# A change to a kernel

A Trainium2 kernel in Tile for eight cores. Each change is traced through the code before it is run; then its result is given, and at the end why.

## The inputs

From the reference program:

~~~python
kernel_name = 'mk_conv_seq_d2_conv_nchw64_1021e3'
~~~

The reference program's inputs, by name, type and shape, before any split over the cores:

~~~text
x: bfloat16 [16, 64, 64, 64]
L0_conv_conv_w1: bfloat16 [64, 64, 3, 3]
L0_conv_conv_b1: bfloat16 [64]
L0_conv_conv_w2: bfloat16 [64, 64, 3, 3]
L0_conv_conv_b2: bfloat16 [64]
L0_conv_in_proj_w: bfloat16 [64, 256]
L0_conv_conv1d_w: bfloat16 [128, 1, 4]
L0_conv_conv1d_b: bfloat16 [128]
L0_conv_x_proj_w: bfloat16 [128, 36]
L0_conv_dt_proj_w: bfloat16 [4, 128]
L0_conv_dt_proj_b: bfloat16 [128]
L0_conv_A_log: bfloat16 [128, 16]
L0_conv_D: bfloat16 [128]
L0_conv_out_proj_w: bfloat16 [128, 64]
L1_conv_w_cam: bfloat16 [64, 64]
L1_conv_w_q: bfloat16 [32, 64]
L1_conv_w_k: bfloat16 [32, 64]
L1_conv_w_v: bfloat16 [64, 64]
L1_conv_w_bn: bfloat16 [64, 128]
~~~

## The kernel

This version passes the check below.

~~~python
import concourse.bass as bass
import concourse.tile as tile
from concourse import mybir
from concourse.masks import make_identity
F32 = mybir.dt.float32
BF = mybir.dt.bfloat16
AF = mybir.ActivationFunctionType
ALU = mybir.AluOpType
AX = mybir.AxisListType
T = 1024
NCH = 4
NS = 16
def input_shard_spec():
    return {"x": (("core_a", "core_b", "hbm"), None, None, None)}
def kernel(tc, ins, outs):
    nc = tc.nc
    out = outs[0]
    with tc.sbuf_pool(name="sb", bufs=1) as sb, tc.psum_pool(name="ps", bufs=1) as ps:
        K(tc, nc, ins, out, sb, ps).run()
class Im:
    pass
class InOrder:
    def __init__(self, tc, eng):
        self.tc, self.eng = tc, eng
    def __getattr__(self, name):
        f = getattr(self.eng, name)
        def g(*a, **k):
            return self.tc.keep_in_program_order(f(*a, **k))
        return g
class Engines:
    def __init__(self, tc, nc):
        self.dram_tensor = nc.dram_tensor
        for e in ("tensor", "vector", "scalar", "gpsimd", "sync"):
            setattr(self, e, InOrder(tc, getattr(nc, e)))
class K:
    def __init__(self, tc, nc, ins, out, sb, ps):
        self.tc, self.nc, self.ins, self.out, self.sb, self.ps = tc, Engines(tc, nc), ins, out, sb, ps
        self.raw = nc
        self.pw = {k[8:]: v for k, v in ins.items() if k.startswith("L0_conv_")}
        self.aw = {k[8:]: v for k, v in ins.items() if k.startswith("L1_conv_")}
        self.n = 0
    def t(self, shape, dt, tag, bufs=1):
        self.n += 1
        return self.sb.tile(shape, dt, name=f"{tag}_{self.n}", tag=tag, bufs=bufs)
    def big(self):
        self.n += 1
        return self.ps.tile([128, 1024], F32, name=f"big_{self.n}", tag="big", bufs=2)
    def yb(self):
        self.n += 1
        return self.ps.tile([128, 1024], F32, name=f"y_{self.n}", tag="y", bufs=1)
    def mm(self, shape=(128, 512), dt=F32):
        self.n += 1
        return self.ps.tile(list(shape), dt, name=f"m_{self.n}", tag="m", bufs=1)
    def av(self):
        self.n += 1
        return self.ps.tile([128, 512], F32, name=f"av_{self.n}", tag="av", bufs=1)
    def job(self, pe, evac, eng="v", first=True):
        self.mq[0 if first else 1].append((pe, evac, eng))
    def job_evac(self, eng="va"):
        if self.mp is not None and self.mp[2] in eng:
            ev, x, _ = self.mp
            self.mp = None
            ev(x)
            return True
        return False
    def job_start(self):
        if self.mp is None:
            for q in self.mq:
                if q:
                    pe, ev, e = q.pop(0)
                    self.mp = (ev, pe(), e)
                    return
    def later(self, d, f):
        self.misc.setdefault(self.hs + d, []).append(f)
    def run_misc(self):
        for f in self.misc.pop(self.hs, []):
            f()
        self.job_evac()
    def run(self):
        self.misc, self.hs = {}, 0
        self.hold, self.inflight = False, 0
        self.queue, self.mq, self.mp = [], ([], []), None
        self.t_dve = self.t_act = 0.0
        self.weights()
        self.conv_alloc()
        self.conv_weights(1)
        self.conv1(0, 16, True)
        self.conv1(16, 17, True)
        self.conv_weights(2)
        self.conv2(0, 16, True)
        self.rest_weights()
        im = [self.setup_image(0), self.setup_image(1)]
        self.pre([(im[0], 0)], [])
        steps = [(i, c, k) for i in range(2) for c in range(NCH) for k in range(NS // 2)]
        N = len(steps)
        def at(st, f):
            self.misc.setdefault(2 * st, []).append(f)
        at(-2, lambda: self.conv1(17, 33))
        at(0, lambda: self.conv2(16, 32))
        at(1, lambda: self.conv1(33, 49))
        at(3, lambda: self.pre([(im[0], 1), (im[1], 1)], [(im[0], 1), (im[1], 1), (im[0], 0)]))
        at(5, lambda: self.conv2(32, 48))
        at(6, lambda: self.conv1(49, 64))
        at(7, lambda: self.conv2(48, 64))
        at(9, lambda: self.pre([(im[0], 2), (im[1], 2)], [(im[0], 2), (im[1], 2)]))
        at(13, lambda: self.pre([(im[0], 3), (im[1], 3)], [(im[0], 3), (im[1], 3)]))
        at(17, lambda: self.pre([(im[1], 0)], [(im[1], 0)]))
        self.S = {}
        for s in range(-3, N + 2):
            if s + 3 < N:
                i, c, k = steps[s + 3]
                self.loads(s + 3, im[i], c, k)
            if 0 <= s + 2 < N:
                self.da(s + 2)
            for d in (1, 2):
                if 0 <= s + d < N and (s + d) % 4 == 3 == 2 * d - 1 or 0 <= s + d < N and d == 1 and (s + d) % 4 != 3:
                    self.dbu(s + d)
            for m in range(2):
                self.hs = 2 * s + m
                self.run_misc()
                if 0 <= s < N:
                    self.scan1(s, m)
                    self.fill(3.3, 1.04)
                self.job_start()
            if 0 <= s < N:
                self.hc(s)
            if 2 <= s <= N + 1:
                self.sums(s - 2)
                i, c, k = steps[s - 2]
                if k == NS // 2 - 1:
                    self.later(2, lambda i=i, c=c: self.post(im[i], c))
        while self.misc or self.queue or self.mp or any(self.mq):
            self.hs += 1
            self.run_misc()
            if self.queue:
                self.queue.pop(0)()
            self.job_start()
        self.send(im[0])
        self.send(im[1])
    def fill(self, dve, act):
        self.t_dve += dve
        self.t_act += act
        while self.queue and self.t_act + 0.9 <= self.t_dve:
            self.queue.pop(0)()
            self.t_act += 0.9
            if not self.job_evac("a"):
                self.job_start()
        if not self.queue:
            self.t_act = max(self.t_act, self.t_dve)
    def weights(self):
        nc, t, pw, aw = self.nc, self.t, self.pw, self.aw
        self.xin = t([128, 64, 64], BF, "vT", 2)
        xf = self.ins["x"].rearrange("b c h w -> (b c) h w")
        for r0, r1 in ((0, 18), (18, 34), (34, 64)):
            nc.sync.dma_start(out=self.xin[:, r0:r1, :], in_=xf[:, r0:r1, :])
        self.wb, self.cw, self.cb, self.cbs = [], [], [], []
        for k in (1, 2):
            wb = t([128, 128, 9], BF, "h", 4)
            nc.vector.memset(wb[0:64, 64:128, :], 0.0)
            nc.vector.memset(wb[64:128, 0:64, :], 0.0)
            for im in range(2):
                nc.scalar.dma_start(
                    out=wb[64 * im:64 * im + 64, 64 * im:64 * im + 64, :].rearrange("p a b -> p (a b)"),
                    in_=pw[f"conv_w{k}"].rearrange("o i a b -> o (i a b)"))
            b0 = t([128, 1], BF, f"cb{k}b")
            for im in range(2):
                nc.scalar.dma_start(out=b0[64 * im:64 * im + 64, :], in_=pw[f"conv_b{k}"][:].unsqueeze(1))
            self.wb.append((wb, b0))
        idf = t([128, 128], F32, "idf")
        make_identity(self.raw, idf[:])
        idb = t([128, 128], BF, "idb")
        nc.vector.tensor_copy(idb[:], idf[:])
        self.idf, self.idb = idf, idb
    def conv_weights(self, k):
        nc, t = self.nc, self.t
        wb, b0 = self.wb[k - 1]
        wt = t([128, 9, 128], BF, f"cwt{k}")
        for n0, n1, tag in ((0, 5, "m"), (5, 9, "av")):
            p = self.ps.tile([128, 5, 128], BF, name=f"cwp{k}{n0}", tag=tag, bufs=1)
            for j in range(n0, n1):
                self.nc.tensor.transpose(p[:, j - n0, :], wb[:, :, j], self.idb[:])
            nc.vector.tensor_copy(wt[:, n0:n1, :], p[:, 0:n1 - n0, :])
        b1 = t([128, 1], F32, f"cb{k}f")
        nc.vector.tensor_copy(b1[:], b0[:])
        b2 = t([128, 1], F32, f"cb{k}s")
        nc.vector.tensor_scalar(b2[:], b1[:], 0.01, None, ALU.mult)
        self.cbs.append(b2)
        self.cw.append(wt)
        self.cb.append(b1)
    def rest_weights(self):
        nc, t, pw, aw = self.nc, self.t, self.pw, self.aw
        idf, idb = self.idf, self.idb
        win = t([128, 256], BF, "win")
        for im in range(2):
            nc.sync.dma_start(out=win[64 * im:64 * im + 64, :], in_=pw["in_proj_w"][:, :])
        self.win = win
        c1 = t([128, 128, 4], BF, "c1")
        nc.sync.dma_start(out=c1[:].rearrange("p d j -> p (d j)"),
                            in_=pw["conv1d_w"].rearrange("d a j -> (d a j)").unsqueeze(0).broadcast_to([128, 512]))
        wj = t([128, 4, 128], BF, "wj")
        for j in range(4):
            nc.vector.tensor_tensor(wj[:, j, :], win[:, 0:128], c1[:, :, j], ALU.mult)
        self.wj = wj
        def vec(name, key):
            b0 = t([128, 1], BF, name + "b")
            nc.sync.dma_start(out=b0[:], in_=pw[key][:].unsqueeze(1))
            b1 = t([128, 1], F32, name + "f")
            nc.vector.tensor_copy(b1[:], b0[:])
            return b1
        self.c1b = vec("c1bias", "conv1d_b")
        self.dtb = vec("dtbias", "dt_proj_b")
        Dv = vec("Dv", "D")
        self.diagD = t([128, 128], BF, "diagD")
        nc.vector.tensor_scalar(self.diagD[:], idf[:], Dv[:], None, ALU.mult)
        xp = t([128, 36], BF, "xp")
        nc.sync.dma_start(out=xp[:], in_=pw["x_proj_w"][:, :])
        self.xp = xp
        dtw = t([4, 128], BF, "dtw")
        nc.sync.dma_start(out=dtw[:], in_=pw["dt_proj_w"][:, :])
        p = self.mm((4, 128), BF)
        self.nc.tensor.transpose(p[:], xp[:, 0:4], idb[:])
        xpT = t([4, 128], BF, "xpT")
        nc.vector.tensor_copy(xpT[:], p[:])
        p = self.mm((128, 128))
        self.nc.tensor.matmul(p[:], xpT[:], dtw[:], start=True, stop=True)
        self.wdt = t([128, 128], BF, "wdt")
        nc.vector.tensor_copy(self.wdt[:], p[:])
        al = t([128, NS], BF, "al")
        alv = pw["A_log"].rearrange("(g d) n -> n d g", d=8)
        for n in range(NS):
            nc.sync.dma_start(out=al[8 * n:8 * n + 8, :], in_=alv[n])
        i8 = t([128, 8], F32, "i8")
        nc.vector.tensor_reduce(i8[:], idf[:].rearrange("p (n d) -> p d n", d=8), axis=AX.X, op=ALU.add)
        self.sel = t([128, 4, 32], BF, "sel")
        nc.vector.memset(self.sel[:], 0.0)
        for r in range(4):
            nc.vector.tensor_copy(self.sel[:, r, 8 * r:8 * r + 8], i8[:])
        alf = t([128, NS], F32, "alf")
        nc.vector.tensor_scalar(alf[:], al[:], 85.0, None, ALU.min)
        ae = t([128, NS], F32, "ae")
        self.nc.scalar.activation(ae[:], alf[:], AF.Exp)
        self.A = t([128, NS], F32, "A")
        nc.vector.tensor_scalar(self.A[:], ae[:], -1.0, None, ALU.mult)
        self.wo = t([128, 2, 64], BF, "wo")
        for im in range(2):
            nc.sync.dma_start(out=self.wo[:, im, :], in_=pw["out_proj_w"][:, :])
        wq = t([32, 64], BF, "wq")
        nc.sync.dma_start(out=wq[:], in_=aw["w_q"][:, :])
        wk = t([32, 64], BF, "wk")
        nc.sync.dma_start(out=wk[:], in_=aw["w_k"][:, :])
        p = self.mm((64, 64))
        self.nc.tensor.matmul(p[:], wq[:], wk[:], start=True, stop=True)
        self.gT = t([64, 2, 64], BF, "gT")
        nc.vector.tensor_copy(self.gT[:, 0, :], p[:])
        nc.vector.tensor_copy(self.gT[:, 1, :], p[:])
        ga = t([64, 64], F32, "gabs")
        g1 = t([64, 1], F32, "g1")
        self.nc.scalar.activation(ga[:], p[:], AF.Abs, accum_out=g1[:])
        p = self.mm((64, 64))
        self.nc.tensor.transpose(p[:], ga[:], idf[0:64, 0:64])
        g2 = t([64, 1], F32, "g2")
        nc.vector.tensor_reduce(g2[:], p[:], axis=AX.X, op=ALU.add)
        g3 = t([64, 1], F32, "g3")
        nc.vector.tensor_scalar(g3[:], g1[:], g2[:], 0.5, ALU.add, ALU.mult)
        self.gb = t([64, 128], F32, "gb")
        nc.vector.tensor_copy(self.gb[:], g3[:].to_broadcast([64, 128]))
        wc = t([64, 64], BF, "wc")
        nc.sync.dma_start(out=wc[:], in_=aw["w_cam"][:, :])
        self.wvc = t([64, 128], BF, "wvc")
        p = self.mm((64, 64), BF)
        self.nc.tensor.transpose(p[:], wc[:], idb[0:64, 0:64])
        nc.vector.tensor_copy(self.wvc[:, 64:128], p[:])
        wbn = t([64, 128], BF, "wbn")
        nc.sync.dma_start(out=wbn[:], in_=aw["w_bn"][:, :])
        p = self.mm((128, 64), BF)
        self.nc.tensor.transpose(p[:], wbn[:], idb[0:64, 0:64])
        self.wbnT = t([128, 64], BF, "wbnT")
        nc.vector.tensor_copy(self.wbnT[:], p[:])
        wv = t([128, 64], BF, "wv")
        nc.sync.dma_start(out=wv[64:128, :], in_=aw["w_v"][:, :])
        p = self.mm((64, 64))
        self.nc.tensor.matmul(p[:], wv[64:128, :], self.wbnT[64:128, :], start=True, stop=True)
        nc.vector.tensor_copy(self.wvc[:, 0:64], p[:])
    def conv_alloc(self):
        self.y1 = self.t([128, 64, 64], BF, "vT", 2)
        self.y2 = self.t([128, 64, 64], BF, "xk", 2)
    def conv1(self, r0, r1, first=False):
        self.conv(self.xin, self.y1, 0, r0, r1, first)
    def conv2(self, r0, r1, first=False):
        self.conv(self.y1, self.y2, 1, r0, r1, first)
    def conv(self, src, dst, k, row0, row1, first):
        nc, t = self.nc, self.t
        taps = [(1, 1)] + [(a, b) for a in range(3) for b in range(3) if (a, b) != (1, 1)]
        p = self.big()
        for r0 in range(row0, row1, 8):
            r1 = min(r0 + 8, row1)
            off = 64 * (r0 - row0)
            po = p[:, off:off + 64 * (r1 - r0)].rearrange("p (r w) -> p r w", w=64)
            for q, (dy, dx) in enumerate(taps):
                lo = max(r0, 1 - dy)
                hi = min(r1, 65 - dy)
                wl, wh = max(0, 1 - dx), min(64, 65 - dx)
                self.nc.tensor.matmul(
                    po[:, lo - r0:hi - r0, wl:wh], self.cw[k][:, dy * 3 + dx, :],
                    src[:, lo + dy - 1:hi + dy - 1, wl + dx - 1:wh + dx - 1],
                    start=(q == 0), stop=(q == 8))
        if first:
            self.conv_evac(dst, k, row0, row1, p)
        else:
            self.later(1, lambda: self.conv_evac(dst, k, row0, row1, p))
    def conv_evac(self, dst, k, row0, row1, p):
        nc, t = self.nc, self.t
        n = 64 * (row1 - row0)
        lo_ = t([128, T], F32, "qp", 2)
        self.nc.scalar.activation(lo_[:, 0:n], p[:, 0:n], AF.Identity, bias=self.cbs[k][:], scale=0.01)
        nc.vector.scalar_tensor_tensor(dst[:, row0:row1, :].rearrange("p r w -> p (r w)"), p[:, 0:n],
                                       self.cb[k][:], lo_[:, 0:n], ALU.add, ALU.max)
    def setup_image(self, i):
        t = self.t
        im = Im()
        im.i = i
        im.u, im.zs, im.dr, im.acc = {}, {}, {}, {}
        im.xk = None
        im.carry = t([128, NS], BF, "carry", 2)
        im.xm = im.res = im.mc = None
        im.done = []
        return im
    def pre(self, us_of, zs_of):
        nc, t = self.nc, self.t
        H = (slice(0, 512), slice(512, 1024))
        us = {}
        self.hold = True
        while self.inflight:
            self.queue.pop(0)()
            self.t_act += 0.9
        self.hold = False
        def store(im, name, c, src, rows, eng=nc.scalar):
            d = nc.dram_tensor(f"{name}_{im.i}_{c}", [rows, T], BF)
            eng.dma_start(out=d[:, :], in_=src[:])
            im.dr.setdefault(c, {})[name] = d
        def project(group, w, taps):
            ps = [self.big() for _ in group]
            for q in range(2):
                for n, j in enumerate(taps):
                    for (im, c), p in zip(group, ps):
                        pt = slice(64 * im.i, 64 * im.i + 64)
                        y = self.y2[pt].rearrange("p r w -> p (r w)")
                        s0 = c * T + 512 * q
                        sh = 3 - j
                        lo = max(s0, sh)
                        nc.tensor.matmul(p[:, 512 * q + lo - s0:512 * q + 512], w(pt, j), y[:, lo - sh:s0 + 512 - sh],
                                         start=(n == 0), stop=(n == len(taps) - 1))
            return ps
        for g in range(0, len(us_of), 2):
            for (im, c), p in zip(us_of[g:g + 2], project(us_of[g:g + 2], lambda pt, j: self.wj[pt, j, :], (3, 2, 1, 0))):
                us[im.i, c] = t([128, T], BF, "u", 2)
                nc.scalar.activation(us[im.i, c][:], p[:], AF.Silu, bias=self.c1b[:])
        for g in range(0, len(zs_of), 2):
            for (im, c), p in zip(zs_of[g:g + 2], project(zs_of[g:g + 2], lambda pt, j: self.win[pt, 128:256], (3,))):
                z = t([128, T], BF, "zs", 2)
                nc.scalar.activation(z[:], p[:], AF.Silu)
                store(im, "zs", c, z, 128)
        for im, c in us_of:
            u = us[im.i, c]
            de = t([128, T], BF, "de", 2)
            p = self.big()
            for q in range(2):
                nc.tensor.matmul(p[:, H[q]], self.wdt[:], u[:, H[q]], start=True, stop=True)
            nc.scalar.activation(de[:], p[:], AF.Softplus, bias=self.dtb[:])
            store(im, "de", c, de, 128)
            bcs = t([32, T], BF, "bcs", 2)
            p = self.big()
            for q in range(2):
                nc.tensor.matmul(p[0:32, H[q]], self.xp[:, 4:36], u[:, H[q]], start=True, stop=True)
            nc.scalar.activation(bcs[:], p[0:32, :], AF.Copy)
            store(im, "bc", c, bcs, 32)
            du = t([128, T], BF, "du", 2)
            first = c == 0 and im.i == 0
            eng = nc.vector if first else nc.gpsimd
            eng.tensor_tensor(du[:], de[:], u[:], ALU.mult)
            store(im, "du", c, du, 128, nc.sync if first else nc.gpsimd)
            store(im, "u", c, u, 128)
        self.t_act += 2.9 * len(us_of) + len(zs_of) + 3.9
    def loads(self, s, im, c, k):
        nc, t = self.nc, self.t
        o = Im()
        self.S[s] = o
        o.im, o.c, o.k = im, c, k
        dr = im.dr[c]
        de, du, bc = dr["de"], dr["du"], dr["bc"]
        if k == 0:
            im.br = t([128, T], BF, "br", 2)
            im.cr = t([128, T], BF, "cr", 2)
            nc.sync.dma_start(out=im.br[:], in_=bc[0:16, :].unsqueeze(1).broadcast_to([16, 8, T]))
            nc.sync.dma_start(out=im.cr[:], in_=bc[16:32, :].unsqueeze(1).broadcast_to([16, 8, T]))
        if k == 2:
            im.u[c] = t([128, T], BF, "ul", 2)
            nc.sync.dma_start(out=im.u[c][:], in_=dr["u"][:, :])
        if k == 7:
            im.zs[c] = t([128, T], BF, "zl", 2)
            nc.sync.dma_start(out=im.zs[c][:], in_=dr["zs"][:, :])
        o.br, o.cr = im.br, im.cr
        dev = de[:, :].rearrange("(j r d) t -> r d j t", r=4, d=8)
        duv = du[:, :].rearrange("(j r d) t -> r d j t", r=4, d=8)
        r, jj = k // 2, k % 2
        o.dl = t([128, 2, T], BF, "dl", 3)
        o.db = t([128, 2, T], BF, "db", 4)
        for tile_, view in ((o.dl, dev), (o.db, duv)):
            for m in range(2):
                nc.sync.dma_start(out=tile_[:, m, :],
                                  in_=view[r][:, 2 * jj + m, :].unsqueeze(0).broadcast_to([16, 8, T]))
    def dbu(self, s):
        o = self.S[s]
        eng = self.nc.gpsimd if s % 4 == 3 else self.nc.vector
        eng.tensor_tensor(o.db[:], o.db[:], o.br[:].unsqueeze(1).to_broadcast([128, 2, T]), ALU.mult)
    def da(self, s):
        o = self.S[s]
        o.da = []
        for m in range(2):
            g = 4 * (2 * (o.k % 2) + m) + o.k // 2
            d = self.t([128, T], F32, "da", 6)
            self.nc.scalar.activation(d[:], o.dl[:, m, :], AF.Exp, scale=self.A[:, g:g + 1])
            o.da.append(d)
    def scan1(self, s, m):
        nc = self.nc
        o = self.S[s]
        if m == 0:
            o.h = self.t([128, 2, T], BF, "h", 4)
        n = 2 * o.k + m
        init = 0.0 if o.c == 0 else o.im.carry[:, n:n + 1]
        nc.vector.tensor_tensor_scan(o.h[:, m, :], o.da[m][:], o.db[:, m, :], init, ALU.mult, ALU.add)
    def hc(self, s):
        nc = self.nc
        o = self.S[s]
        if o.c < NCH - 1:
            nc.gpsimd.tensor_copy(o.im.carry[:, 2 * o.k:2 * o.k + 2].unsqueeze(2), o.h[:, :, T - 1:T])
        nc.gpsimd.tensor_tensor(o.h[:], o.h[:], o.cr[:].unsqueeze(1).to_broadcast([128, 2, T]), ALU.mult)
    def sums(self, s):
        nc = self.nc
        o = self.S.pop(s)
        im, c = o.im, o.c
        r, jj = o.k // 2, o.k % 2
        if o.k == 0:
            im.py = self.yb()
            for q in range(2):
                self.nc.tensor.matmul(im.py[:, 512 * q:512 * q + 512], self.diagD[:], im.u[c][:, 512 * q:512 * q + 512],
                                 start=True, stop=False)
        for q in range(2):
            for m in range(2):
                j = 2 * jj + m
                self.nc.tensor.matmul(im.py[32 * j:32 * j + 32, 512 * q:512 * q + 512], self.sel[:, r, :],
                                 o.h[:, m, 512 * q:512 * q + 512], start=False, stop=(r == 3),
                                 tile_position=(0, 32 * j))
    def post(self, im, c):
        nc, t = self.nc, self.t
        sl = slice(T * c, T * c + T)
        H = (slice(0, 512), slice(512, 1024))
        eng = "a" if im.i == 0 else "v"
        yg = t([128, T], BF, "yg", 1)
        nc.vector.tensor_tensor(yg[:], im.py[:], im.zs[c][:], ALU.mult)
        x1 = t([128, T], BF, "x1", 1)
        if im.xk is None:
            im.xk = t([128, 4096], BF, "xk", 2)
            im.qp = t([128, 4096], BF, "qp", 2)
            im.vT = t([128, 32, 192], BF, "vT", 2)
            nc.gpsimd.memset(im.vT[:, :, 64:128], 1.0)
        def out_proj(q):
            def pe():
                p = self.mm()
                self.nc.tensor.matmul(p[:], self.wo[:].rearrange("p a b -> p (a b)"), yg[:, H[q]], start=True, stop=True)
                return p
            def evac(p):
                self.evac(im, x1[:, H[q]], p[:])
                if q == 1:
                    self.later(1, bound)
            self.job(pe, evac, eng)
        def bound():
            xm = t([64, 1], F32, "xm", 4)
            nc.vector.tensor_reduce(xm[:], x1[0:64, :], axis=AX.X, op=ALU.max, apply_absolute_value=True)
            if im.xm is not None:
                xn = t([64, 1], F32, "xm", 4)
                nc.vector.tensor_tensor(xn[:], xm[:], im.xm[:], ALU.max)
                xm = xn
            im.xm = xm
            x2 = t([64, 1], F32, "x2", 2)
            nc.vector.tensor_tensor(x2[:], xm[:], xm[:], ALU.mult)
            def pe():
                p = self.mm((128, 1))
                self.nc.tensor.matmul(p[:], self.gb[:], x2[:], start=True, stop=True)
                return p
            def evac(p):
                s = t([128, 1], F32, "s", 2)
                nc.vector.tensor_scalar(s[:], p[:], 30.0, None, ALU.is_le)
                im.s = s
                nc.vector.tensor_scalar(im.xk[:, sl], x1[:], s[:], None, ALU.mult)
                for q in range(2):
                    qproj(q)
                for h in range(2):
                    values(h)
            self.later(1, lambda: self.job(pe, evac))
        def qproj(q):
            def pe():
                p = self.mm()
                self.nc.tensor.matmul(p[:], self.gT[:].rearrange("p a b -> p (a b)"), x1[0:64, H[q]], start=True, stop=True)
                return p
            def evac(p):
                dst = im.qp[:, T * c + 512 * q:T * c + 512 * q + 512]
                if im.i == 0:
                    self.nc.scalar.activation(dst, p[:], AF.Copy, scale=im.s[:])
                    self.t_act += 0.5
                else:
                    nc.vector.tensor_scalar(dst, p[:], im.s[:], None, ALU.mult)
            self.job(pe, evac, eng)
        def values(h):
            m0 = 8 * c + 4 * h
            def pe():
                p = self.mm()
                for q in range(4):
                    m = m0 + q
                    self.nc.tensor.matmul(p[:, 128 * q:128 * q + 128], im.xk[0:64, 128 * m:128 * m + 128], self.wvc[:],
                             start=True, stop=True)
                return p
            def evac(p):
                dst = im.vT[:, m0:m0 + 4, :].rearrange("p a (b e) -> p a b e", b=3)[:, :, 0:3:2, :]
                self.evac(im, dst, p[:].rearrange("p (a b e) -> p a b e", a=4, b=2))
                if h == 1:
                    self.queue += self.attn_units(im, c)
                    if c == NCH - 1:
                        self.later(1, lambda: self.channel(im))
            self.job(pe, evac, eng)
        for q in range(2):
            out_proj(q)
    def evac(self, im, dst, src):
        if im.i == 0:
            self.nc.scalar.activation(dst, src, AF.Copy)
            self.t_act += 0.5
        else:
            self.nc.vector.tensor_copy(dst, src)
    def attn_units(self, im, c):
        nc, t = self.nc, self.t
        last = c == NCH - 1
        units = []
        for qb in range(2 * c + 2):
            m0, m1 = (0, 8 * c + 8) if qb >= 2 * c else (8 * c, 8 * c + 8)
            units += [(qb, m, m == m0, m == m1 - 2) for m in range(m0, m1, 2)]
        pes = {}
        cur = [None]
        evac = [None]
        def energy(j):
            if j >= len(units) or j in pes:
                return
            qb, m, _, _ = units[j]
            pes[j] = self.big()
            self.inflight += 1
            for g in range(2):
                nc.tensor.matmul(pes[j][:, 512 * g:512 * g + 512],
                                 im.xk[64 * g:64 * g + 64, 128 * (m + g):128 * (m + g) + 128],
                                 im.qp[64 * g:64 * g + 64, 512 * qb:512 * qb + 512], start=True, stop=True)
        def unit(j):
            qb, m, first, end = units[j]
            energy(j)
            if not self.hold:
                energy(j + 1)
            pt = t([128, 1024], BF, "P", 3)
            nc.scalar.activation(pt[:], pes[j][:], AF.Exp)
            self.inflight -= 1
            if not self.hold:
                energy(j + 2)
            if evac[0] is not None:
                evac[0]()
                evac[0] = None
            if first:
                cur[0] = self.av()
            po = cur[0]
            for g in range(2):
                self.nc.tensor.matmul(po[:], im.vT[:, m + g, 0:128], pt[:, 512 * g:512 * g + 512],
                                 start=(first and g == 0), stop=(end and g == 1))
            if end:
                def ev():
                    a = t([128, 512], F32, "acc", 9)
                    self.nc.scalar.activation(a[:], po[:], AF.Copy)
                    self.t_act += 0.48
                    def add():
                        if qb in im.acc:
                            nc.gpsimd.tensor_tensor(a[:], a[:], im.acc[qb][:], ALU.add)
                        im.acc[qb] = a
                        if last:
                            im.done.append(qb)
                            if im.mc is not None:
                                self.finals(im)
                    self.later(1, add)
                if j == len(units) - 1:
                    ev()
                else:
                    evac[0] = ev
        return [lambda j=j: unit(j) for j in range(len(units))]
    def channel(self, im):
        nc, t = self.nc, self.t
        e0 = t([64, 64], F32, "ce0", 2)
        e = t([64, 64], F32, "ce", 2)
        sm = t([64, 1], F32, "csm", 2)
        nm = t([64, 1], F32, "cnm", 2)
        def energy():
            p = self.mm((64, 64))
            for m in range(32):
                self.nc.tensor.matmul(p[:], im.vT[:, m, 128:192], im.vT[:, m, 128:192], start=(m == 0), stop=(m == 31))
            return p
        def rowmax(p):
            mx = t([64, 1], F32, "cmx", 2)
            nc.vector.tensor_copy(e0[:], p[:])
            nc.vector.tensor_reduce(mx[:], e0[:], axis=AX.X, op=ALU.max)
            nc.vector.tensor_scalar(nm[:], mx[:], -1.0, None, ALU.mult)
            self.later(2, lambda: self.nc.scalar.activation(e[:], e0[:], AF.Exp, bias=nm[:], accum_out=sm[:]))
            self.later(3, normalise)
        def normalise():
            r = t([64, 1], F32, "crc", 2)
            nc.vector.reciprocal(r[:], sm[:])
            at = t([64, 64], BF, "cat", 2)
            nc.vector.tensor_scalar(at[:], e[:], r[:], None, ALU.mult)
            def pe():
                p = self.mm((64, 64))
                self.nc.tensor.matmul(p[:], at[:], self.wbnT[0:64, :], start=True, stop=True)
                return p
            def evac(p):
                im.mc = t([64, 64], BF, "mc", 2)
                nc.vector.tensor_copy(im.mc[:], p[:])
                self.finals(im)
            self.later(1, lambda: self.job(pe, evac))
        self.job(energy, rowmax)
    def finals(self, im):
        done, im.done = im.done, []
        for qb in done:
            self.final(im, qb)
    def final(self, im, qb):
        nc, t = self.nc, self.t
        a = im.acc[qb]
        w = [None]
        def pe0():
            p = self.mm((128, 4, 128))
            for j in range(4):
                self.nc.tensor.transpose(p[:, j, :], a[:, 128 * j:128 * j + 128], self.idf[:])
            return p
        def evac0(p):
            r = t([128, 4], F32, "fr", 2)
            nc.vector.reciprocal(r[:], p[:, :, 64])
            w[0] = t([128, 4, 64], BF, "fw", 3)
            nc.vector.tensor_tensor(w[0][:], p[:, :, 0:64], r[:].unsqueeze(2).to_broadcast([128, 4, 64]), ALU.mult)
            self.later(1, lambda: self.job(pe1, evac1))
        def pe1():
            pf = self.mm((64, 512))
            qs = slice(512 * qb, 512 * qb + 512)
            self.nc.tensor.matmul(pf[:], im.mc[:], im.xk[0:64, qs], start=True, stop=False)
            self.nc.tensor.matmul(pf[:], self.idb[0:64, 0:64], im.xk[0:64, qs], start=False, stop=False)
            for j in range(4):
                self.nc.tensor.matmul(pf[:, 128 * j:128 * j + 128], w[0][:, j, :], self.idb[:], start=False, stop=(j == 3))
            return pf
        def evac1(pf):
            if im.res is None:
                im.mine = nc.dram_tensor(f"mine_{im.i}", [64, 4096], BF)
            im.res = t([64, 512], BF, "res", 2)
            nc.vector.tensor_copy(im.res[:], pf[:])
            nc.sync.dma_start(out=im.mine[:, 512 * qb:512 * qb + 512], in_=im.res[:])
        self.job(pe0, evac0, first=False)
    def send(self, im):
        nc = self.nc
        from concourse.kernels.custom_comms.mesh import tile_mesh_allgather_device
        ev = nc.dram_tensor(f"every_{im.i}", [8, 64, 4096], BF)
        tile_mesh_allgather_device(self.tc, ev[:, :, :], im.mine[:, :], replica_groups=[list(range(8))])
        o = self.out.rearrange("(r i) c h w -> r i c (h w)", i=2)
        nc.sync.dma_start(out=o[:, im.i], in_=ev[:, :, :])
~~~

## The check

Each version is built for the chip and then run in the instruction-level simulator with its race detector on. The run must end, and the outputs must be finite and agree with the reference within bounds. A version can fail by a data race, a semaphore race, a deadlock, NaN or inf, wrong values, a read of memory that it has not written, or a refusal by the build. The simulator fills memory that was never written with NaN and refuses most reads of bytes that still belong to an earlier tile. Tile gives a tile its slot at its first write; tiles of one tag take their slots in the order in which the code first writes them, while other ready work may be reordered; a deadlock over slots is found when the kernel is built.

## Change 1, to the kernel above

~~~diff
--- before.py
+++ after.py
@@ -8,7 +8,8 @@
 ALU = mybir.AluOpType
 AX = mybir.AxisListType
 T = 1024
-NCH = 4
+CHUNKS = (((0, 1024), (1024, 1024), (2048, 1024), (3072, 1024)),
+          ((0, 1024), (1024, 1024), (2048, 1024), (3072, 512), (3584, 512)))
 NS = 16
 def input_shard_spec():
     return {"x": (("core_a", "core_b", "hbm"), None, None, None)}
@@ -91,7 +92,7 @@
         self.rest_weights()
         im = [self.setup_image(0), self.setup_image(1)]
         self.pre([(im[0], 0)], [])
-        steps = [(i, c, k) for i in range(2) for c in range(NCH) for k in range(NS // 2)]
+        steps = [(i, c, k) for i in range(2) for c in range(len(CHUNKS[i])) for k in range(NS // 2)]
         N = len(steps)
         def at(st, f):
             self.misc.setdefault(2 * st, []).append(f)
@@ -120,7 +121,8 @@
                 self.run_misc()
                 if 0 <= s < N:
                     self.scan1(s, m)
-                    self.fill(3.3, 1.04)
+                    f = self.S[s].n / T
+                    self.fill(3.6 * f, 1.04 * f)
                 self.job_start()
             if 0 <= s < N:
                 self.hc(s)
@@ -385,56 +387,62 @@
         nc, t = self.nc, self.t
         o = Im()
         self.S[s] = o
-        o.im, o.c, o.k = im, c, k
-        dr = im.dr[c]
+        t0, n = CHUNKS[im.i][c]
+        o.im, o.c, o.k, o.n = im, c, k, n
+        dr = im.dr[t0 // T]
+        ts = slice(t0 % T, t0 % T + n)
         de, du, bc = dr["de"], dr["du"], dr["bc"]
         if k == 0:
             im.br = t([128, T], BF, "br", 2)
             im.cr = t([128, T], BF, "cr", 2)
-            nc.sync.dma_start(out=im.br[:], in_=bc[0:16, :].unsqueeze(1).broadcast_to([16, 8, T]))
-            nc.sync.dma_start(out=im.cr[:], in_=bc[16:32, :].unsqueeze(1).broadcast_to([16, 8, T]))
+            nc.sync.dma_start(out=im.br[:, 0:n], in_=bc[0:16, ts].unsqueeze(1).broadcast_to([16, 8, n]))
+            nc.sync.dma_start(out=im.cr[:, 0:n], in_=bc[16:32, ts].unsqueeze(1).broadcast_to([16, 8, n]))
         if k == 2:
             im.u[c] = t([128, T], BF, "ul", 2)
-            nc.sync.dma_start(out=im.u[c][:], in_=dr["u"][:, :])
+            nc.sync.dma_start(out=im.u[c][:, 0:n], in_=dr["u"][:, ts])
         if k == 7:
             im.zs[c] = t([128, T], BF, "zl", 2)
-            nc.sync.dma_start(out=im.zs[c][:], in_=dr["zs"][:, :])
+            nc.sync.dma_start(out=im.zs[c][:, 0:n], in_=dr["zs"][:, ts])
         o.br, o.cr = im.br, im.cr
-        dev = de[:, :].rearrange("(j r d) t -> r d j t", r=4, d=8)
-        duv = du[:, :].rearrange("(j r d) t -> r d j t", r=4, d=8)
+        dev = de[:, ts].rearrange("(j r d) t -> r d j t", r=4, d=8)
+        duv = du[:, ts].rearrange("(j r d) t -> r d j t", r=4, d=8)
         r, jj = k // 2, k % 2
         o.dl = t([128, 2, T], BF, "dl", 3)
         o.db = t([128, 2, T], BF, "db", 4)
         for tile_, view in ((o.dl, dev), (o.db, duv)):
             for m in range(2):
-                nc.sync.dma_start(out=tile_[:, m, :],
-                                  in_=view[r][:, 2 * jj + m, :].unsqueeze(0).broadcast_to([16, 8, T]))
+                nc.sync.dma_start(out=tile_[:, m, 0:n],
+                                  in_=view[r][:, 2 * jj + m, :].unsqueeze(0).broadcast_to([16, 8, n]))
     def dbu(self, s):
         o = self.S[s]
+        n = o.n
         eng = self.nc.gpsimd if s % 4 == 3 else self.nc.vector
-        eng.tensor_tensor(o.db[:], o.db[:], o.br[:].unsqueeze(1).to_broadcast([128, 2, T]), ALU.mult)
+        eng.tensor_tensor(o.db[:, :, 0:n], o.db[:, :, 0:n], o.br[:, 0:n].unsqueeze(1).to_broadcast([128, 2, n]),
+                          ALU.mult)
     def da(self, s):
         o = self.S[s]
         o.da = []
         for m in range(2):
             g = 4 * (2 * (o.k % 2) + m) + o.k // 2
             d = self.t([128, T], F32, "da", 6)
-            self.nc.scalar.activation(d[:], o.dl[:, m, :], AF.Exp, scale=self.A[:, g:g + 1])
+            self.nc.scalar.activation(d[:, 0:o.n], o.dl[:, m, 0:o.n], AF.Exp, scale=self.A[:, g:g + 1])
             o.da.append(d)
     def scan1(self, s, m):
         nc = self.nc
         o = self.S[s]
         if m == 0:
             o.h = self.t([128, 2, T], BF, "h", 4)
-        n = 2 * o.k + m
-        init = 0.0 if o.c == 0 else o.im.carry[:, n:n + 1]
-        nc.vector.tensor_tensor_scan(o.h[:, m, :], o.da[m][:], o.db[:, m, :], init, ALU.mult, ALU.add)
+        g = 2 * o.k + m
+        init = 0.0 if o.c == 0 else o.im.carry[:, g:g + 1]
+        nc.vector.tensor_tensor_scan(o.h[:, m, 0:o.n], o.da[m][:, 0:o.n], o.db[:, m, 0:o.n], init, ALU.mult, ALU.add)
     def hc(self, s):
         nc = self.nc
         o = self.S[s]
-        if o.c < NCH - 1:
-            nc.gpsimd.tensor_copy(o.im.carry[:, 2 * o.k:2 * o.k + 2].unsqueeze(2), o.h[:, :, T - 1:T])
-        nc.gpsimd.tensor_tensor(o.h[:], o.h[:], o.cr[:].unsqueeze(1).to_broadcast([128, 2, T]), ALU.mult)
+        n = o.n
+        if o.c < len(CHUNKS[o.im.i]) - 1:
+            nc.gpsimd.tensor_copy(o.im.carry[:, 2 * o.k:2 * o.k + 2].unsqueeze(2), o.h[:, :, n - 1:n])
+        nc.gpsimd.tensor_tensor(o.h[:, :, 0:n], o.h[:, :, 0:n], o.cr[:, 0:n].unsqueeze(1).to_broadcast([128, 2, n]),
+                                ALU.mult)
     def sums(self, s):
         nc = self.nc
         o = self.S.pop(s)
@@ -453,11 +461,13 @@
                                  tile_position=(0, 32 * j))
     def post(self, im, c):
         nc, t = self.nc, self.t
-        sl = slice(T * c, T * c + T)
+        t0, n = CHUNKS[im.i][c]
+        nq = n // 512
+        sl = slice(t0, t0 + n)
         H = (slice(0, 512), slice(512, 1024))
         eng = "a" if im.i == 0 else "v"
         yg = t([128, T], BF, "yg", 1)
-        nc.vector.tensor_tensor(yg[:], im.py[:], im.zs[c][:], ALU.mult)
+        nc.vector.tensor_tensor(yg[:, 0:n], im.py[:, 0:n], im.zs[c][:, 0:n], ALU.mult)
         x1 = t([128, T], BF, "x1", 1)
         if im.xk is None:
             im.xk = t([128, 4096], BF, "xk", 2)
@@ -471,12 +481,12 @@
                 return p
             def evac(p):
                 self.evac(im, x1[:, H[q]], p[:])
-                if q == 1:
+                if q == nq - 1:
                     self.later(1, bound)
             self.job(pe, evac, eng)
         def bound():
             xm = t([64, 1], F32, "xm", 4)
-            nc.vector.tensor_reduce(xm[:], x1[0:64, :], axis=AX.X, op=ALU.max, apply_absolute_value=True)
+            nc.vector.tensor_reduce(xm[:], x1[0:64, 0:n], axis=AX.X, op=ALU.max, apply_absolute_value=True)
             if im.xm is not None:
                 xn = t([64, 1], F32, "xm", 4)
                 nc.vector.tensor_tensor(xn[:], xm[:], im.xm[:], ALU.max)
@@ -492,10 +502,10 @@
                 s = t([128, 1], F32, "s", 2)
                 nc.vector.tensor_scalar(s[:], p[:], 30.0, None, ALU.is_le)
                 im.s = s
-                nc.vector.tensor_scalar(im.xk[:, sl], x1[:], s[:], None, ALU.mult)
-                for q in range(2):
+                nc.vector.tensor_scalar(im.xk[:, sl], x1[:, 0:n], s[:], None, ALU.mult)
+                for q in range(nq):
                     qproj(q)
-                for h in range(2):
+                for h in range(nq):
                     values(h)
             self.later(1, lambda: self.job(pe, evac))
         def qproj(q):
@@ -504,7 +514,7 @@
                 self.nc.tensor.matmul(p[:], self.gT[:].rearrange("p a b -> p (a b)"), x1[0:64, H[q]], start=True, stop=True)
                 return p
             def evac(p):
-                dst = im.qp[:, T * c + 512 * q:T * c + 512 * q + 512]
+                dst = im.qp[:, t0 + 512 * q:t0 + 512 * q + 512]
                 if im.i == 0:
                     self.nc.scalar.activation(dst, p[:], AF.Copy, scale=im.s[:])
                     self.t_act += 0.5
@@ -512,7 +522,7 @@
                     nc.vector.tensor_scalar(dst, p[:], im.s[:], None, ALU.mult)
             self.job(pe, evac, eng)
         def values(h):
-            m0 = 8 * c + 4 * h
+            m0 = t0 // 128 + 4 * h
             def pe():
                 p = self.mm()
                 for q in range(4):
@@ -523,12 +533,12 @@
             def evac(p):
                 dst = im.vT[:, m0:m0 + 4, :].rearrange("p a (b e) -> p a b e", b=3)[:, :, 0:3:2, :]
                 self.evac(im, dst, p[:].rearrange("p (a b e) -> p a b e", a=4, b=2))
-                if h == 1:
+                if h == nq - 1:
                     self.queue += self.attn_units(im, c)
-                    if c == NCH - 1:
+                    if t0 + n == 4096:
                         self.later(1, lambda: self.channel(im))
             self.job(pe, evac, eng)
-        for q in range(2):
+        for q in range(nq):
             out_proj(q)
     def evac(self, im, dst, src):
         if im.i == 0:
@@ -538,10 +548,11 @@
             self.nc.vector.tensor_copy(dst, src)
     def attn_units(self, im, c):
         nc, t = self.nc, self.t
-        last = c == NCH - 1
+        t0, n = CHUNKS[im.i][c]
+        last = t0 + n == 4096
         units = []
-        for qb in range(2 * c + 2):
-            m0, m1 = (0, 8 * c + 8) if qb >= 2 * c else (8 * c, 8 * c + 8)
+        for qb in range((t0 + n) // 512):
+            m0, m1 = 0 if qb >= t0 // 512 else t0 // 128, (t0 + n) // 128
             units += [(qb, m, m == m0, m == m1 - 2) for m in range(m0, m1, 2)]
         pes = {}
         cur = [None]
~~~

### Trace

**Step 1. The diff, hunk by hunk.**
- `NCH` is replaced by `CHUNKS`, pairs (start, length). Image 0 has four chunks of 1024. Image 1 has three of 1024 and two of 512.
- `steps` counts `len(CHUNKS[i])`: 32 steps for image 0, 40 for image 1, so N = 72.
- `fill` is called with 3.6·f and 1.04·f, f = `o.n / T`.
- `loads` takes `t0, n`, picks `dr[t0 // T]` and slice `ts`, and writes columns `0:n` of tiles tagged br, cr, ul, zl, dl and db.
- `dbu`, `da`, `scan1` and `hc` work on columns `0:n`; the carry is column `n - 1`.
- `sums` appears only as context: its first lines at the end of one hunk, its last line at the start of the next.
- `post` uses `nq = n // 512`, `sl`, yg, x1, and offsets from `t0`.
- `attn_units` derives `qb`, `m0`, `m1` and `last` from `t0, n`.

**Step 2. Remaining uses of `NCH`.** The uses were in `steps`, `hc`, `values` and `attn_units`, and each is replaced. No name is left dangling.

**Step 3. The DRAM sources.** Is every `dr` entry written before its load?
- For image 1, starts 0, 1024, 2048, 3072, 3584 give `t0 // T` = 0, 1, 2, 3, 3. For the last, `ts` = 512:1024.
- `pre` stores tensors for c = 0..3, and image 1's last, c = 3, is issued at step 13. The first load from it is for step 32 + 24 = 56, issued at s = 53.
- `zs` for image 1 chunk 0 comes at step 17, and its load (k = 7, step 39) at s = 36.

Both orders hold in the code, and `im.u` and `im.zs` are dictionaries, so key 4 is legal.

**Step 4. The scan and its carry.** First trip, step 0: n = 1024 and init is 0.0. Middle trip, step 48 (image 1, c = 2): init is a carry column and the carry written is column 1023. Step 56 (c = 3): n = 512, and `hc` copies `o.h[:, :, 511:512]`, since 3 < 4. Step 64 (c = 4) starts from that carry and writes none, since 4 < 4 is false. The column index was renamed `g`, so it does not collide with a length. The recurrence is continuous over 3072..3583 and 3584..4095.

**Step 5. The half-width products.** `o.db[:, :, 0:n]` has shape [128, 2, 512], as does the broadcast of `o.br[:, 0:n]`. br and cr were filled in `0:n` at k = 0 of the same chunk. Engines are unchanged and the operands lie in SBUF. Shapes agree.

**Step 6. Does `sums` follow the shorter chunk?** The hunk headers settle whether it was edited. The hunk `-385,56 +387,62` ends before old line 441 and new line 449, an offset of 8; the next is `-453,11 +461,13`, again an offset of 8. No hunk covers the body between, so it is what the first listing prints:

`for q in range(2): self.nc.tensor.matmul(im.py[:, 512 * q:512 * q + 512], self.diagD[:], im.u[c][:, 512 * q:512 * q + 512], ...`

and `o.h[:, m, 512 * q:512 * q + 512]` in a second `for q in range(2)`.

By hand, for image 1:
- Step 32 (c = 0, k = 0): n = 1024, u and h are written in columns 0..1023, both q read written bytes.
- Step 56 (c = 3, k = 0), whose `sums` is issued at s = 58: `im.u[3]` is a fresh ul tile. Its only write is the DMA `out=im.u[c][:, 0:n]` with n = 512. At q = 1 the diagD matmul reads `im.u[3][:, 512:1024]`, which nothing wrote under that tile.
- In the same call the sel matmuls at q = 1 read `o.h[:, m, 512:1024]`. The writers of that h tile are `scan1` on `0:o.n` and `hc` on `0:n`, both stopping at 512.
- Step 71 (the last) has the same shape: columns 0..511 written, 512..1023 read.

**Step 7. What lies in those bytes?** Tag ul has 2 slots. Image 1 takes its fourth ul tile at c = 3, after image 0's four, so the slot holds an earlier chunk's u in columns 512..1023. Tag h has 4 slots, long since used by the weight blocks and earlier scans, so those columns belong to an earlier step's h. The check refuses most reads of bytes that still belong to an earlier tile.

Could the result be harmless? `post` reads only `im.py[:, 0:n]`, so columns 512..1023 of py are discarded and the finite stale data would not reach an output. That closes a wrong-value worry, not the read itself: the matmul still names the bytes as its moving operand.

**Step 8. `post` with nq = 1.** `out_proj(0)` writes x1 columns 0..511, `bound` follows at q == 0 and reduces `x1[0:64, 0:512]`. `im.xk[:, 3072:3584]` takes `x1[:, 0:512]`. `qproj(0)` writes `im.qp` 3072..3583, and `values(0)` has m0 = 24 and fills vT blocks 24..27. For c = 4, m0 = 28 fills 28..31. All widths agree, and xk, qp and vT are whole before `channel`.

**Step 9. Attention units.** The assignment parses as a pair: `0 if qb >= t0 // 512 else t0 // 128`, and `(t0 + n) // 128`. c = 3: qb 0..5 take m 24..27, qb 6 takes 0..27. c = 4: qb 0..6 take 28..31, qb 7 takes 0..31. Every query block covers all 32 key blocks exactly once. `last` is true only at c = 4.

**Step 10. Slots and a possible deadlock.** Tag acc has 9 buffers. Image 1 holds 2, 4, 6, 7, then 8 accumulators, with one new tile while an old one is added, so nine suffice for that image. py: post for k = 7 is queued by `later(2)` at half-step 2s + 1, runs at 2s + 3, before the next chunk's `sums` at the end of step s + 1. Chunks keep 8 steps, so x1 and yg with one buffer get the same spacing. The new `fill` numbers alter only pacing of the queue, and `pre` still drains `inflight` before taking big tiles. No cycle shows up.

**Step 11. Weighing.** The reads in step 6 occur on every schedule, because no instruction writes columns 512..1023 of those ul and h tiles. They come first at the diagD matmul of image 1's fourth chunk (or the neighbouring sel matmuls), late in the run. No earlier fault was found, and no build cycle. The forecast is that the simulator will refuse the read of bytes belonging to an earlier tile.

Verdict before the run: it reads memory that it has not written, or goes out of bounds (chance of passing: 4 in 100).

### Result

The version read memory that it had not written, or went out of bounds.

~~~text
concourse.bass_interp.WorkerFailure: Worker process crashed during simulation: 1 (exit code 1), 2 (exit code 1), 3 (exit code 1), 4 (exit code 1), 5 (exit code 1), 6 (exit code 1), 7 (exit code 1), 8 (exit code 1)
Worker 1 raised RuntimeError: Attempt to read data for sbuf tensor ul_914_3363 (id: 648) accessed memory that's potentially conflicting with
- ul_614_2332 (line 45, id: 449)
(The other workers' errors are in this exception's `raised`, and on stderr.)
~~~

## Trying a fix

Step 6 found it: `ul_914_3363` is likely the `im.u[3]` tile of image 1, read at q = 1, and `ul_614_2332` the slot's earlier ul tile. Both `for q in range(2)` loops in `sums` must stop at `o.n`; the sel loop repeats the slip on `o.h`.

~~~diff
--- before.py
+++ after.py
@@ -451,8 +451,8 @@
         if o.k == 0:
             im.py = self.yb()
-            for q in range(2):
+            for q in range(o.n // 512):
                 self.nc.tensor.matmul(im.py[:, 512 * q:512 * q + 512], self.diagD[:], im.u[c][:, 512 * q:512 * q + 512],
                                  start=True, stop=False)
-        for q in range(2):
+        for q in range(o.n // 512):
             for m in range(2):
                 j = 2 * jj + m
~~~

With n = 512 both loops run only q = 0, so ul and h are read in columns 0..511, which were written. Columns 512..1023 of `im.py` stay unwritten, and `post` reads only `0:n`. The patch removes matmuls and adds no tile, so it brings no new slot wait. The remaining risk is a fault in the later half chunks that the stop hid; the widths, carry and accumulator counts, at most eight held and one new, speak against it. Chance of passing: 91 in 100.

The patched version passed the check.

The run confirms that the build and all eight cores pass with both loops bounded by `o.n`; the patched version was not run on a chip. The patch cures the fault: the reads of unwritten columns are gone, and no part of the change or overlap is given up. The `o.h` hunk was not tested alone. "At most eight held and one new" counts image 1 alone, while image 0 shares the tag `acc`. That the message's tiles are `im.u[3]` and its predecessor was a marked guess.

## Why change 1 failed

The deciding rule comes from the check: most reads of bytes that still belong to an earlier tile are refused, a matmul's read of its moving operand among them, whether or not its result is used. In the passing kernel every load and scan filled all 1024 columns, so the same loops were sound.

A chip would likely be unharmed. q = 1 lands in columns 512..1023 of `im.py`, which `post` does not read for a half chunk. By the Trainium skill's PSUM page, the clear stays inside the 2 KiB bank holding the output, so q = 0's bank is untouched.

The trace in hindsight. The forecast was right, by the right cause. Step 6 decided it: no hunk of the diff covers the body of `sums`, so it was unedited. Step 7 rightly predicted the kind of refusal and saw that the discarded half of py does not excuse the read.

Step 10 counted the `acc` slots for image 1 alone; that both versions built, and that the patched version passed, settles the doubt about a deadlock. The over-read of `h` in step 6 is not shown by the failing run, and the patched version does not have it.

To carry over. When a change lets some chunks fill only part of a fixed-size tile, follow every reader of that tile, including functions the diff leaves unedited, and check for each chunk that the reader stays within the columns written for that chunk.
